# A change to a kernel

A Trainium2 kernel in raw Bass. Each change is traced through the code before it is run; then its result is given, and at the end why.

## The inputs

From the reference program:

~~~python
kernel_name = 'mk_gnn_resnorm_d2_gnn_r8_4a3870'
~~~

The reference program's inputs, by name, type and shape:

~~~text
x: float32 [12500, 64]
src: int32 [200000]
dst: int32 [200000]
edge_attr_32: float32 [200000, 32]
edge_type_8: int32 [200000]
L0_gnn_u: float32 [16, 32]
L0_gnn_W1: float32 [192, 64]
L0_gnn_b1: float32 [64]
L0_gnn_W2: float32 [160, 64]
L0_gnn_b2: float32 [64]
L1_gnn_fc_weight: float32 [8, 64, 64]
L1_gnn_attn_weight: float32 [8, 128, 1]
~~~

## The kernel

This version passes the check below. Parts that the changes do not touch are left out, as marked.

~~~python
import concourse.bass as bass
from concourse import mybir
from contextlib import ExitStack
import collections
F32 = mybir.dt.float32
BF16 = mybir.dt.bfloat16
I32 = mybir.dt.int32
ALU = mybir.AluOpType
ACT = mybir.ActivationFunctionType
AXX = mybir.AxisListType.X
P = 128
N = 12500
D = 64
DE = 32
R = 8
E = 200000
NB = -(-N // P)
NP = NB * P
NT = -(-E // P)
O = 8
# ... lines 21 to 23 left out
SO = -(-(NT + NB - 1) // (4 * O)) * 4
NS = SO * O
# ... lines 26 to 37 left out
assert NS >= NT + NB - 1 and NS % P == 0 and TO % Q == 0 and SO % Q == 0 and SO % G == 0
# ... lines 39 to 46 left out
def bank(ctx, nc, name, shape, dtype=F32):
    t = ctx.enter_context(nc.psum_tensor(name, [P, 512 if dtype is F32 else 1024], dtype))
# ... lines 49 to 80 left out
def phase_inputs(nc, A):
    with ExitStack() as ctx:
        sem = lambda n: ctx.enter_context(nc.semaphore(n))
        sb = lambda n, s, d: ctx.enter_context(nc.sbuf_tensor(n, s, d))
# ... lines 85 to 88 left out
        fct = A.rhs1[:, 0:R * D].rearrange("i (r c) -> i r c", c=D)
# ... lines 90 to 95 left out
        PART = [(0, 4), (4, QC)]
        pB = [[bank(ctx, nc, f"p_b{k}{h}", [P, b - a, 2 * D]) for h, (a, b) in enumerate(PART)] for k in range(2)]
# ... lines 98 to 103 left out
        block = ctx.enter_context(nc.Block())
# ... lines 105 to 107 left out
        def _(e):
# ... lines 109 to 126 left out
        def _(e):
# ... lines 128 to 147 left out
        def _(e):
# ... lines 149 to 163 left out
            for i, (q0, q1) in enumerate(CHUNKS):
                e.wait_ge(s_pb, i + 1)
                e.copy(pairs[:, q0:q0 + PART[0][1], :], pB[i % 2][0]).then_inc(s_be, 1)
        @block.tensor
        def _(e):
            e.wait_ge(s_wb, 32)
            for i, (q0, q1) in enumerate(CHUNKS):
# ... lines 171 to 174 left out
                for h, (a, b) in enumerate(PART):
                    for q in range(a, b):
                        last = e.matmul(pB[i % 2][h][:, q - a, :], xTB[:, q0 + q, :], A.W1b2[:, :], start=True, stop=True)
# ... lines 178 to 185 left out
        def _(e):
            done = Chain(e, s_v)
            def moved(i):
                q0, q1 = CHUNKS[i]
                e.wait_ge(s_pb, i + 1)
                e.tensor_copy(pairs[:, q0 + PART[1][0]:q1, :], pB[i % 2][1]).then_inc(s_bo, 1)
# ... lines 192 to 207 left out
            e.tensor_reduce(out=cnt[:, :], in_=gt[:, :, :].rearrange("p c k -> p (c k)"), axis=AXX, op=ALU.add).then_inc(s_cnt, 1)
# ... lines 209 to 229 left out
def phase_order(nc, A):
    with ExitStack() as ctx:
        sem = lambda n: ctx.enter_context(nc.semaphore(n))
        sb = lambda n, s, d: ctx.enter_context(nc.sbuf_tensor(n, s, d))
# ... lines 234 to 256 left out
        block = ctx.enter_context(nc.Block())
        flat = lambda a: a.rearrange("(c z) -> c z", z=1)
        @block.sync
        def _(e):
# ... lines 261 to 289 left out
        def _(e):
            bad = descends(e, A, "or_pool")
            with e.If(bad > 0):
# ... lines 293 to 296 left out
                with e.Fori(0, NTP) as t:
                    take(e, s_pos)
                    for k, (col, to, at) in enumerate(((0, flat(A.dst_s), posi), (1, A.srcT_s.rearrange("p (t z) -> (p t) z", z=1), posT),
# ... lines 300 to 302 left out
                        e.indirect_dma_start(out=to, in_=src, in_offset=None,
                                             out_offset=bass.IndirectOffsetOnAxis(ap=at[:, 0:1], axis=0)).then_inc(s_sc[k], 16)
        @block.vector
        def _(e):
            done = Chain(e, s_v)
            bad = descends(e, A, "or_dve")
            with e.If(bad > 0):
# ... lines 310 to 323 left out
                with e.Fori(0, NTP) as t:
# ... lines 325 to 328 left out
                    done(e.tensor_reduce(out=pos[:, :], in_=at[:, :], axis=AXX, op=ALU.add))
# ... lines 330 to 340 left out
        def _(e):
# ... lines 342 to 354 left out
        def _(e):
# ... lines 356 to 360 left out
def weave(*streams):
    streams = list(streams)
    while streams:
        for g in list(streams):
            if next(g, streams) is streams:
                streams.remove(g)
# ... lines 367 to 374 left out
def gathers(e, A, ring, table, idx, s_g, landed, used, summed, ping=None, echo=None, first=NT, free={}):
# ... lines 376 to 379 left out
    for t in range(NT):
# ... lines 381 to 385 left out
        if s >= RT and j in (2, 4, 6):
            e.wait_ge(summed, O * (s - RT + BEHIND - 1) + j)
        if j % 4 == 1 and t > first:
            e.wait_ge(echo, ECHO * ((t - first) // 4 + 1))
        e.indirect_dma_start(out=ring[:, place(t), :], out_offset=None, in_=table[:, :],
                             in_offset=bass.IndirectOffsetOnAxis(ap=idx[:, t:t + 1], axis=0)).then_inc(s_g[s % len(s_g)], 16)
# ... lines 392 to 401 left out
def phase_layer0(nc, A):
# ... lines 403 to 405 left out
    with ExitStack() as ctx:
        sem = lambda n: ctx.enter_context(nc.semaphore(n))
        sb = lambda n, s, d: ctx.enter_context(nc.sbuf_tensor(n, s, d))
        pb = lambda n, s: bank(ctx, nc, n, s)
        ring = sb("ring0", [P, RING, D], F32)
        OH = sb("oh0", [P, QO, O, P], F32)
        OHT = sb("oht0", [P, 2, O, P], BF16)
# ... lines 413 to 426 left out
        pM = ctx.enter_context(nc.psum_tensor("p0_m", [P, 4, 512], F32))
# ... lines 428 to 431 left out
        pT = pb("p0_t", [P, O, D])
        pS = [pb(f"p0_s{h}", [P, O, D]) for h in range(2)]
        pI = ctx.enter_context(nc.psum_tensor("p0_i", [P, 512], F32))
# ... lines 435 to 446 left out
        S = {n: sem("l0_" + n) for n in names}
# ... lines 448 to 453 left out
        block = ctx.enter_context(nc.Block())
        @block.sync
        def _(e):
# ... lines 457 to 475 left out
        def _(e):
            gathers(e, A, ring, A.Btab, idx, s_g, S["landed"], S["full"], S["acc"], S["ping"], S["echo"], EARLY, {XT0 // O: (T["a"], len(CHUNKS))})
        @block.scalar
        def _(e):
# ... lines 480 to 533 left out
            def relus(of):
                for s in range(QE):
                    attributes(s, of)
                for s in range(SO):
# ... lines 538 to 540 left out
                    if s % G == 0 and s + G < SO:
                        rows_loaded(e, A, drow, s_dr, S["oht"], s // G + 1)
                    if s and s + QE - 1 < SO:
# ... lines 544 to 552 left out
        def _(e):
# ... lines 554 to 622 left out
            for s in range(SO + 1):
                if s < SO:
                    e.reg_load(breg, A.brow[0:1, s * O:(s + 1) * O])
                    e.wait_ge(S["oht"], s + 1)
                    for j in range(O):
# ... lines 628 to 630 left out
                        e.matmul(parts(j), OHT[:, s % 2, j, :], A.A3[:, bass.ds(b, 1), :].rearrange("p a c -> p (a c)"),
# ... lines 632 to 646 left out
        def _(e):
# ... lines 648 to 653 left out
            def remainder(i):
# ... lines 655 to 658 left out
                for h in range(2):
                    ins = e.tensor_tensor(out=rA[:, i % 2, :, h, :], in0=pA[i % 2][h], in1=A3v[:, q0:q1, h, 0:D], op=ALU.subtract)
# ... lines 661 to 719 left out
            e.scalar_tensor_tensor(out=A.typT, in0=idx[:, :], scalar=float(R), in1=A.typT, op0=ALU.mult, op1=ALU.add).then_inc(T["ix"], 1)
# ... lines 721 to 734 left out
            def onehots(s):
                if s >= QO:
                    e.wait_ge(S["s"], s - QO + 1)
                e.tensor_tensor(out=OH[:, s % QO, :, :], in0=iota.unsqueeze(1).to_broadcast([P, O, P]),
                                in1=A.dstl[:, s * O:(s + 1) * O].unsqueeze(2).to_broadcast([P, O, P]),
                                op=ALU.is_equal)
                e.wait_ge(s_dr[s // G % 2], 16 * (s // G // 2 + 1))
                e.tensor_scalar(out=OHT[:, s % 2, :, :], in0=drow[:, s // G % 2, s % G, :, :], scalar1=A.kcol[:, 0:1], scalar2=None,
                                op0=ALU.is_equal).then_inc(S["oht"], 1)
            def summed(s, j):
                if s == 0 and j == 0:
                    e.wait_ge(T["zero"], 1)
                if j == 0:
                    e.wait_ge(S["s"], s + 1)
                if s or j:
                    e.wait_ge(S["acc"], s * O + j)
                b = e.snap(breg[j], min_val=0, max_val=NB)
                acc = A.acc0[:, bass.ds(b, 1), :]
                e.tensor_tensor(out=acc, in0=acc, in1=pS[s % 2][:, j:j + 1, :], op=ALU.add).then_inc(S["acc"], 1)
# ... lines 754 to 759 left out
            def added(s, j):
# ... lines 761 to 763 left out
                ins = e.tensor_tensor(out=pT[:, j:j + 1, :], in0=pT[:, j:j + 1, :], in1=full[:, bass.ds(t, 1), :], op=ALU.add)
# ... lines 765 to 767 left out
            onehots(0)
            for s in range(SO + 2):
                if s + 1 < SO:
                    onehots(s + 1)
                if s < SO:
                    if s:
                        e.wait_ge(S["msg"], s)
                    for h in range(2):
                        e.wait_ge(S[f"m{h}"], s + 1)
                        e.tensor_reduce(out=pT[:, h * H:(h + 1) * H, :], in_=half(h), axis=AXX, op=ALU.add).then_inc(T["dve"], 1)
                if s >= 2:
                    e.reg_load(breg, A.brow[0:1, (s - 2) * O:(s - 1) * O])
                if s < SO:
# ... lines 781 to 785 left out
                for j in range(O):
                    if s >= 2:
                        summed(s - 2, j)
                    if s < SO:
                        added(s, j)
def phase_mid(nc, A):
# ... lines 792 to 795 left out
    with ExitStack() as ctx:
        sem = lambda n: ctx.enter_context(nc.semaphore(n))
        sb = lambda n, s, d: ctx.enter_context(nc.sbuf_tensor(n, s, d))
# ... lines 799 to 805 left out
        Zst = sb("Z_stage", [P, ZR, 2, R, ZW], F32)
        Sst = sb("S_stage", [P, 2, QC, 2, 2 * R], F32)
        Spt = sb("S_parts", [P, 2, LNB, R, 4], BF16)
        b2 = sb("b2", [P, D], F32)
        brf = sb("block_row", [1, NS + 1], F32)
        awb = sb("aw_bcast", [P, R, 2 * D], F32)
        prod = sb("fc_aw", [P, 2, R, D], F32)
        rhsS = sb("rhs_s", [P, 4 * R], F32)
        fct = A.rhs1[:, 0:R * D].rearrange("i (r c) -> i r c", c=D)
# ... lines 815 to 819 left out
        turned = lambda k, n: pt[k % 2][:, 0:n * P].rearrange("p (q k) -> p q k", k=P)
        QS = [(0, 4), (4, QC)]
        pS = lambda k: pt[k][:, 3 * P:3 * P + (QS[k][1] - QS[k][0]) * 4 * R].rearrange("p (q c) -> p q c", c=4 * R)
        s_b2, s_pt, s_tc, s_w, s_o1, s_ln, s_sub, s_sq, s_var, s_root, s_x1 = (sem("mid_" + n) for n in (
            "b2 turned copied w2 o1 ln sub sq var root x1").split())
# ... lines 825 to 828 left out
        block = ctx.enter_context(nc.Block())
        Zv = A.Ztab.rearrange("(b p r) c -> p b (r c)", p=P, r=R)
# ... lines 831 to 836 left out
        use = {u: n for n, u in enumerate(USES)}
        @block.tensor
        def _(e):
            e.matmul(pz[0][0][:, 0:D], A.ones[0:1, :], A.b2row[0:1, :], start=True, stop=True).then_inc(s_b2, 1)
            def transposed(what, i, steps=(0, 1, 2)):
                n = use[what, i]
                for k in steps:
# ... lines 844 to 852 left out
                    for q in range(q0, q1):
                        b = i * LNB + 2 * q
                        src = (A.acc0 if what == "agg" else A.x1)[:, b:b + 2, :].rearrange("p b d -> p (b d)")
                        last = e.transpose(turned((3 * n + k) % 2, 3)[:, q - q0, :], src, A.ident[:, :])
# ... lines 857 to 870 left out
            def scores(i):
                e.wait_ge(s_tc, 3 * use["x1", i] + 3)
                if i == 0:
                    e.wait_ge(s_b2, 7)
                for k, (q0, q1) in enumerate(QS):
                    for q in range(q0, q1):
                        last = e.matmul(pS(k)[:, q - q0, :], x1T[:, i % 2, q, :], rhsS[:, :], start=True, stop=True)
                last.then_inc(s_ps, 1)
            def projected(i, q):
# ... lines 880 to 887 left out
                for h in range(2):
                    r = slice(h * D, (h + 1) * D)
                    last = e.matmul(pz[n % 2][h], x1T[r, i % 2, q, :], A.rhs1[r, 0:R * D], start=True, stop=True)
# ... lines 891 to 898 left out
            for i in range(NC):
                for q in range(QC):
                    projected(i, q)
                    if i == 0 and q == 1:
                        scores(0)
# ... lines 904 to 909 left out
                    if q == 5 and i + 1 < NC:
                        scores(i + 1)
        @block.scalar
        def _(e):
            e.dma_start(awb[:, :, :], A.aw_in.rearrange("r c z -> (r c z)").partition_broadcast(P)
                        .rearrange("p (r c) -> p r c", r=R)).then_inc(A.s_typ, 16)
# ... lines 916 to 918 left out
            def copied(what, i, steps=(0, 1, 2)):
# ... lines 920 to 926 left out
                for k in steps:
                    q0, q1 = T3[k]
                    e.wait_ge(s_pt, 3 * n + k + 1)
                    e.copy(to[:, i % 2, q0:q1, :], turned((3 * n + k) % 2, q1 - q0)).then_inc(s_tc, 1)
# ... lines 931 to 972 left out
        def _(e):
# ... lines 974 to 979 left out
            for half in range(2):
                e.wait_ge(s_b2, 5)
                for h in range(2):
                    r = slice(h * D, (h + 1) * D)
                    ins = e.tensor_reduce(out=rhsS[r, (2 * h + half) * R:(2 * h + half + 1) * R], in_=prod[r, half, :, :], axis=AXX, op=ALU.add)
# ... lines 985 to 988 left out
            def step(ins):
                nonlocal count
                count += 1
                ins.then_inc(s_ln, 1)
                return count
            def nodes(i):
# ... lines 995 to 999 left out
                for h in range(2):
                    ins = e.tensor_tensor(out=y.rearrange("p (q h) d -> p q h d", h=2)[:, :, h, :], in0=pw(i, h),
# ... lines 1002 to 1005 left out
                k = step(e.scalar_tensor_tensor(out=y, in0=y, scalar=0.0, in1=A.x1[:, blocks(i), :], op0=ALU.max, op1=ALU.add))
                yield
                e.wait_ge(s_ln, k)
                k = step(e.tensor_reduce(out=m, in_=y, axis=AXX, op=ALU.add))
# ... lines 1010 to 1016 left out
                else:
                    e.wait_ge(s_root, 1)
                e.tensor_reduce(out=v, in_=SQ[:, i % 2, :, :], axis=AXX, op=ALU.add).then_inc(s_var, 1)
                yield
                e.wait_ge(s_root, i + 2)
                k = step(e.reciprocal(out=v, in_=v))
                yield
                e.wait_ge(s_ln, k)
                e.tensor_tensor(out=A.x1[:, blocks(i), :], in0=y, in1=over(v), op=ALU.mult).then_inc(s_x1, 1)
            first, second = nodes(0), nodes(1)
            for k in (0, 0, 0, 0, 0, 0, 0, 1, 1, 1, 1, 1, 1, 1):
                next((first, second)[k], None)
            for i in range(NC):
                ahead = nodes(i + 2) if i + 2 < NC else iter(())
                for q in range(QC):
                    n = i * QC + q
                    e.wait_ge(s_z, n + 1)
                    if n >= ZR:
                        e.wait_ge(s_zd[n % ZR], 16 * (n // ZR))
                    e.tensor_copy(Zst[:, n % ZR, 0, :, 0:D], rel(pz[n % 2][0])).then_inc(s_zv, 1)
                    if q != 4:
                        next(ahead, None)
                    if q == QC - 1:
                        next(ahead, None)
                    if n == 2 * QC - 1:
                        e.wait_ge(s_cont, 1)
                        e.tensor_tensor(out=same[:, :], in0=brf[:, 1:NS + 1], in1=brf[:, 0:NS], op=ALU.is_equal).then_inc(s_cont, 1)
        @block.gpsimd
        def _(e):
            done = Chain(e, s_v)
            done(e.memset(Zst[:, :, :, :, D:D + 1], 1.0))
            done(e.memset(Spt[:, :, :, :, 3:4], 0.0))
            done(e.memset(A.S23[:, NB:NB + 1, :], 0.0))
            done(e.memset(brf[:, 0:1], -1.0))
            e.tensor_copy(brf[:, 1:NS + 1], A.brow[0:1, :]).then_inc(s_cont, 1)
            for i in range(NC):
                S = Sst[:, i % 2, :, :, :].rearrange("p q h c -> p (q h) c")
                src, dst = S[:, :, 0:R].unsqueeze(3), S[:, :, R:2 * R]
                ps = lambda k: Spt[:, i % 2, :, :, k:k + 1]
                pd = lambda k: A.S23[:, blocks(i), k * R:(k + 1) * R]
                e.wait_ge(s_se, i + 1)
                if i >= 2:
                    e.wait_ge(s_zp, QC * (i - 1))
                e.tensor_copy(ps(0), src)
                done(e.tensor_copy(pd(0), dst))
                e.tensor_tensor(out=src, in0=src, in1=ps(0), op=ALU.subtract)
                done(e.tensor_tensor(out=dst, in0=dst, in1=pd(0), op=ALU.subtract))
                e.tensor_copy(ps(1), src)
                done(e.tensor_copy(pd(1), dst))
                e.tensor_tensor(out=ps(2), in0=src, in1=ps(1), op=ALU.subtract)
                done(e.tensor_tensor(out=pd(2), in0=dst, in1=pd(1), op=ALU.subtract))
                e.sem_inc(s_pp, 1)
                for q in range(QC):
                    n = i * QC + q
                    if n >= ZR:
                        e.wait_ge(s_zd[n % ZR], 16 * (n // ZR))
                    e.tensor_copy(Zst[:, n % ZR, :, :, D + 1:D + 3],
                                  Spt[:, i % 2, 2 * q:2 * q + 2, :, :].bitcast(F32)).then_inc(s_zp, 1)
        @block.sync
        def _(e):
            for i, (q0, q1) in enumerate(CHUNKS):
                if i % 2 == 0:
                    e.dma_start(xT[:, q0:q1, :], A.xTA_in[:, q0:q1, :]).then_inc(A.s_xc[i], 16)
            for n in range(NQ):
                if n == QC:
                    e.dma_start(A.idx1[:, :], A.ix1_d).then_inc(s_ix, 16)
                    e.dma_start(A.typ1[:, :], A.typ_d).then_inc(s_ix, 16)
                    e.dma_start(A.trow[0:1, :, :].rearrange("a (c s) w -> a c (s w)", c=SC), A.rows_d[:, P:2 * P].unsqueeze(0)).then_inc(s_ix, 16)
                if n == 3 * QC:
                    e.wait_ge(s_cont, 2)
                    e.dma_start(A.cont_d.rearrange("(a k) -> a k", a=1), same[:, :]).then_inc(A.s_x, 16)
                if n == 4 * QC:
                    e.wait_ge(A.s_x, 32)
                    e.dma_start(A.cont1[:, :], A.cont_d.partition_broadcast(P)).then_inc(s_ix, 16)
                e.wait_ge(s_zv, n + 1)
                e.wait_ge(s_za, n + 1)
                e.wait_ge(s_zp, n + 1)
                e.dma_start(Zv[:, 2 * n:2 * n + 2, :], Zst[:, n % ZR, :, :, :].rearrange("p b r c -> p b (r c)")).then_inc(s_zd[n % ZR], 16)
            for k in range(ZR):
                e.wait_ge(s_zd[k], 16 * len(range(k, NQ, ZR)))
# ... lines 1097 to 1102 stand in the diff
        pb = lambda n, s: bank(ctx, nc, n, s)
        ring = sb("ring1", [P, RING, ZW], F32)
        ring_s = ring[:, :, :].bitcast(BF16)
        OH = sb("oh1", [P, QO, O, P], BF16)
        OHT = sb("oht1", [P, QT, O, P], BF16)
        drow = sb("drow1", [P, 2, G, O, P], BF16)
        OHe = sb("ohe", [P, 2, O, P], F32)
        OHx = sb("ohx", [P, 2, O, P], F32)
        idx, typ, cont = A.idx1, A.typ1, A.cont1
        trow, xrow = A.trow, A.xrow
        TY = sb("ty", [P, 3, O, R], BF16)
        pr = sb("prod", [P, O, 3 * R], F32)
        ev = sb("ev", [P, QV, O], F32)
        ms = sb("mslot", [P, O], F32)
        mr = sb("mrun", [P, QV * O + 1], F32)
        m3 = sb("m3", [P, 2, O, 3], BF16)
        rem = sb("mrem", [P, O], F32)
        fd = sb("fd", [P, QV, O], F32)
        ff = sb("ff", [P, QV, O], F32)
        md = sb("md", [P, O], F32)
        ed = sb("ed", [P, 2, O], F32)
        ex = sb("ex", [P, 2, O], F32)
        pX = ctx.enter_context(nc.psum_tensor("p1_x", [P, O, P], F32))
        pE = pb("p1_e", [P, O, 3 * R])
        iota = pb("p1_iota", [P, P])
        p_s = [[ctx.enter_context(nc.psum_tensor(f"p1_s{i}{h}", [P, 512], F32)) for h in range(2)] for i in range(2)]
        pS = [[t[:, 0:4 * (D + 1)].rearrange("p (j c) -> p j c", c=D + 1) for t in pair] for pair in p_s]
        pB = [pair[1][:, 512 - 3 * O:512].rearrange("p (j c) -> p j c", c=3) for pair in p_s]
        names = "oht e ev ohe x m3 b ed ohx s0 s acc dve ex ty landed".split()
        S = {n: sem("l1_" + n) for n in names}
        s_g = [sem(f"l1_g{q}") for q in range(4)]
        s_dr = [sem(f"l1_dr{q}") for q in range(2)]
        s_io = sem("l1_io")
        block = ctx.enter_context(nc.Block())
        @block.sync
        def _(e):
            for g in range(SO // G):
                rows_loaded(e, A, drow, s_dr, S["oht"], g)
        @block.gpsimd
        def _(e):
            gathers(e, A, ring, A.Ztab, idx, s_g, S["landed"], S["s"], S["acc"])
        @block.scalar
        def _(e):
            def weights(s):
                r, o = s % QV, s % 2
                e.wait_ge(S["ed"], s + 1)
                e.activation(ex[:, o, :], ed[:, o, :], ACT.Exp).then_inc(S["ex"], 1)
                e.activation(ff[:, r, :], fd[:, r, :], ACT.Exp)
                e.wait_ge(S["ex"], s + 1)
                for j in range(O):
                    ins = e.activation(OHx[:, o, j, :], OH[:, s % QO, j, :], ACT.Copy, scale=ex[:, o, j:j + 1])
                ins.then_inc(S["ohx"], 1)
            def scored(s):
                e.wait_ge(S["ev"], s + 1)
                for j in range(O):
# ... lines 1158 to 1166 stand in the diff
            breg = [e.alloc_register(f"l1pb{j}") for j in range(O)]
            treg = [e.alloc_register(f"l1pt{j}") for j in range(O)]
            ureg = [e.alloc_register(f"l1pu{j}") for j in range(O)]
            xreg = e.alloc_register("l1px")
            landed = e.alloc_register("l1pn")
            def scores(s):
                e.reg_load(breg, A.brow[0:1, s * O:(s + 1) * O])
                e.reg_load(treg, trow[0:1, s, :])
                e.reg_load(xreg, xrow[0:1, s, 0:1])
                e.reg_alu(landed, xreg, 0, ALU.max)
                e.wait_ge(S["oht"], s + 1)
                if s:
                    e.wait_ge(S["ev"], s)
                for j in range(O):
                    b = e.snap(breg[j], min_val=0, max_val=NB)
                    e.matmul(pE[:, j, :], OHT[:, s % QT, j, :], A.S23[:, bass.ds(b, 1), :], start=True, stop=False)
                    if j == 0:
                        e.wait_ge(S["landed"], e.snap(landed, min_val=1, max_val=TO))
                    t = e.snap(treg[j], min_val=0, max_val=RING - 1)
                    part = ring_s[:, bass.ds(t, 1), 2 * D + 2:2 * D + 5].rearrange("p a i -> p (a i)")
                    last = e.matmul(pE[:, j, :], A.ident_h[:, :], part.unsqueeze(2).to_broadcast([P, 3, R]), start=False, stop=True)
                last.then_inc(S["e"], 1)
            def turned(s):
                e.wait_ge(S["ohe"], s + 1)
                for j in range(O):
                    last = e.transpose(pX[:, j, :], OHe[:, s % 2, j, :], A.ident[:, :])
                last.then_inc(S["x"], 1)
            def spread(s):
                e.wait_ge(S["m3"], s + 1)
                for j in range(O):
                    last = e.matmul(pB[s % 2][:, j, :], OHT[:, s % QT, j, :], m3[:, s % 2, j, :], start=True, stop=True)
                last.then_inc(S["b"], 1)
            def summed(s, h):
                if h == 0:
                    e.reg_load(ureg, trow[0:1, s, :])
                    e.wait_ge(S["ohx"], s + 1)
                for j in range(4 * h, 4 * h + 4):
                    t = e.snap(ureg[j], min_val=0, max_val=RING - 1)
# ... lines 1205 to 1221 stand in the diff
            breg = [e.alloc_register(f"l1vb{j}") for j in range(O)]
            e.tensor_copy(iota, A.iota[:, 0:P]).then_inc(s_io, 1)
            done(e.memset(mr[:, :], 0.0))
            done(e.memset(A.acc1[:, :, :], 0.0))
            count = collections.Counter()
            def step(ins):
                count["dve"] += 1
                ins.then_inc(S["ty"], 1)
            def stepped():
                e.wait_ge(S["ty"], count["dve"])
            def onehots(s):
                e.tensor_tensor(out=OH[:, s % QO, :, :], in0=iota.unsqueeze(1).to_broadcast([P, O, P]),
                                in1=A.dstl[:, s * O:(s + 1) * O].unsqueeze(2).to_broadcast([P, O, P]), op=ALU.is_equal)
                e.tensor_tensor(out=TY[:, s % 3, :, :], in0=iota[:, 0:R].unsqueeze(1).to_broadcast([P, O, R]),
                                in1=typ[:, s * O:(s + 1) * O].unsqueeze(2).to_broadcast([P, O, R]), op=ALU.is_equal)
                e.wait_ge(s_dr[s // G % 2], 16 * (s // G // 2 + 1))
                e.tensor_scalar(out=OHT[:, s % QT, :, :], in0=drow[:, s // G % 2, s % G, :, :], scalar1=A.kcol[:, 0:1], scalar2=None,
                                op0=ALU.is_equal).then_inc(S["oht"], 1)
            def scores(s):
                e.wait_ge(S["e"], s + 1)
                e.wait_ge(S["oht"], s + 1)
                step(e.tensor_tensor(out=pr[:, :, :].rearrange("p s (a r) -> p s a r", r=R),
                                     in0=pE.rearrange("p s (a r) -> p s a r", r=R),
                                     in1=TY[:, s % 3, :, :].unsqueeze(2).to_broadcast([P, O, 3, R]), op=ALU.mult))
                stepped()
                e.tensor_reduce(out=ev[:, s % QV, :], in_=pr[:, :, :], axis=AXX, op=ALU.add).then_inc(S["ev"], 1)
            def maxima(s):
                r = s % QV
                run, last = mr[:, r * O + 1:(r + 1) * O + 1], mr[:, r * O:(r + 1) * O]
                now = cont[:, s * O:(s + 1) * O]
                part = lambda i: m3[:, s % 2, :, i:i + 1]
                if r == 0:
                    step(e.tensor_copy(mr[:, 0:1], mr[:, QV * O:QV * O + 1]))
                e.wait_ge(S["x"], s + 1)
                step(e.tensor_reduce(out=ms[:, :], in_=pX[:, :, :], axis=AXX, op=ALU.max))
                yield
                stepped()
                step(e.tensor_tensor_scan(out=run, data0=now, data1=ms[:, :], initial=mr[:, r * O:r * O + 1], op0=ALU.mult, op1=ALU.max))
                yield
                stepped()
                step(e.tensor_copy(part(0), run.unsqueeze(2)))
                step(e.tensor_tensor(out=fd[:, r, :], in0=last, in1=now, op=ALU.mult))
                yield
                stepped()
                step(e.tensor_tensor(out=rem[:, :].unsqueeze(2), in0=run.unsqueeze(2), in1=part(0), op=ALU.subtract))
                step(e.tensor_tensor(out=fd[:, r, :], in0=fd[:, r, :], in1=run, op=ALU.subtract))
                yield
                stepped()
                step(e.tensor_copy(part(1), rem[:, :].unsqueeze(2)))
                yield
                stepped()
                e.tensor_tensor(out=part(2), in0=rem[:, :].unsqueeze(2), in1=part(1), op=ALU.subtract).then_inc(S["m3"], 1)
            def sums(s):
                e.reg_load(breg, A.brow[0:1, s * O:(s + 1) * O])
                for j in range(O):
                    if j == 0:
                        e.wait_ge(S["s0"], s + 1)
                    elif j == 4:
                        e.wait_ge(S["s"], s + 1)
                    if s or j:
                        e.wait_ge(S["acc"], s * O + j)
                    b = e.snap(breg[j], min_val=0, max_val=NB)
                    acc = A.acc1[:, bass.ds(b, 1), :]
                    e.scalar_tensor_tensor(out=acc, in0=acc, scalar=ff[:, s % QV, j:j + 1], in1=pS[s % 2][j // 4][:, j % 4:j % 4 + 1, :],
                                           op0=ALU.mult, op1=ALU.add).then_inc(S["acc"], 1)
                    yield
            def shifted(s):
                e.wait_ge(S["b"], s + 1)
                step(e.tensor_reduce(out=md[:, :], in_=pB[s % 2], axis=AXX, op=ALU.add))
                stepped()
                e.scalar_tensor_tensor(out=ed[:, s % 2, :], in0=ev[:, s % QV, :], scalar=0.0, in1=md[:, :],
                                       op0=ALU.max, op1=ALU.subtract).then_inc(S["ed"], 1)
# ... lines 1294 to 1307 stand in the diff
    with ExitStack() as ctx:
        sem = lambda n: ctx.enter_context(nc.semaphore(n))
        sb = lambda n, s, d: ctx.enter_context(nc.sbuf_tensor(n, s, d))
        Y = sb("Yo", [P, NB, D], F32)
        SQ = sb("SQo", [P, 2, LNB, D], F32)
        den = sb("den", [P, NB, 1], F32)
        mean = bank(ctx, nc, "po_mean", [P, CH, LNB])
        rstd = bank(ctx, nc, "po_rstd", [P, CH, LNB])
        var = sb("var_o", [P, CH, LNB], F32)
        s_raw, s_y, s_mean, s_sub, s_sq, s_var, s_root, s_rs, s_out, s_oa, s_od = (sem("out_" + n) for n in (
            "raw y mean sub sq var root rstd out out_act dma").split())
        HV = 8
        block = ctx.enter_context(nc.Block())
        LAST = N - (NB - 1) * P
        sl = lambda i: slice(i * LNB, (i + 1) * LNB)
        over = lambda st: st.unsqueeze(2).to_broadcast([P, LNB, D])
        @block.gpsimd
        def _(e):
            e.wait_ge(s_mean, 2)
            for i in range(1, CH):
                e.tensor_tensor(out=Y[:, sl(i), :], in0=A.acc1[:, sl(i), 0:D], in1=den[:, sl(i), :].to_broadcast([P, LNB, D]),
                                op=ALU.mult).then_inc(s_raw, 1)
                e.wait_ge(s_raw, i)
                e.tensor_tensor(out=Y[:, sl(i), :], in0=Y[:, sl(i), :], in1=A.x1[:, sl(i), :], op=ALU.add).then_inc(s_y, 1)
        @block.vector
        def _(e):
            e.tensor_scalar(out=den[:, :, :], in0=A.acc1[:, 0:NB, D:D + 1], scalar1=1e-20, scalar2=None, op0=ALU.max).then_inc(s_mean, 1)
            e.wait_ge(s_mean, 1)
            e.reciprocal(out=den[:, :, :], in_=den[:, :, :]).then_inc(s_mean, 1)
            e.wait_ge(s_mean, 2)
            e.tensor_tensor(out=Y[:, sl(0), :], in0=A.acc1[:, sl(0), 0:D], in1=den[:, sl(0), :].to_broadcast([P, LNB, D]),
                            op=ALU.mult).then_inc(s_mean, 1)
            e.wait_ge(s_mean, 3)
            e.tensor_tensor(out=Y[:, sl(0), :], in0=Y[:, sl(0), :], in1=A.x1[:, sl(0), :], op=ALU.add).then_inc(s_mean, 1)
            def centred(i):
                if i:
                    e.wait_ge(s_y, i)
                else:
                    e.wait_ge(s_mean, 4)
                e.tensor_reduce(out=mean[:, i, :], in_=Y[:, sl(i), :], axis=AXX, op=ALU.add).then_inc(s_mean, 1)
            def subtracted(i):
                e.wait_ge(s_mean, i + 5)
                e.scalar_tensor_tensor(out=Y[:, sl(i), :], in0=over(mean[:, i, :]), scalar=-1.0 / D, in1=Y[:, sl(i), :],
                                       op0=ALU.mult, op1=ALU.add).then_inc(s_sub, 1)
            def varied(i):
                e.wait_ge(s_sq, i + 1)
                e.tensor_reduce(out=var[:, i, :], in_=SQ[:, i % 2, :, :], axis=AXX, op=ALU.add).then_inc(s_var, 1)
            def inverted(i):
                e.wait_ge(s_root, i + 1)
                e.reciprocal(out=rstd[:, i, 0:HV], in_=var[:, i, 0:HV]).then_inc(s_rs, 1)
                e.reciprocal(out=var[:, i, HV:], in_=var[:, i, HV:]).then_inc(s_rs, 1)
            def scaled(i):
                e.wait_ge(s_rs, 2 * i + 1)
                of = slice(i * LNB, i * LNB + HV)
                e.tensor_tensor(out=A.x1[:, of, :], in0=Y[:, of, :], in1=rstd[:, i, 0:HV].unsqueeze(2).to_broadcast([P, HV, D]),
                                op=ALU.mult).then_inc(s_out, 1)
            centred(0)
            subtracted(0)
            for i in range(CH):
                if i + 1 < CH:
                    centred(i + 1)
                varied(i)
                if i + 1 < CH:
                    subtracted(i + 1)
                inverted(i)
                scaled(i)
        @block.scalar
        def _(e):
            def squared(i):
                e.wait_ge(s_sub, i + 1)
                if i >= 2:
                    e.wait_ge(s_var, i - 1)
                e.activation(SQ[:, i % 2, :, :], Y[:, sl(i), :], ACT.Square).then_inc(s_sq, 1)
            def rooted(i):
                e.wait_ge(s_var, i + 1)
                e.activation(var[:, i, :], var[:, i, :], ACT.Sqrt, scale=1.0 / D, bias=A.epsb[:, 0:1]).then_inc(s_root, 1)
            def scaled(i):
                e.wait_ge(s_rs, 2 * i + 2)
                for k in range(HV, LNB):
                    ins = e.activation(A.x1[:, i * LNB + k, :], Y[:, i * LNB + k, :], ACT.Copy, scale=var[:, i, k:k + 1])
# ... lines 1388 to 1395 left out
        def _(e):
# ... lines 1397 to 1404 left out
class Arrays:
    pass
def build(nc, A):
    with ExitStack() as ctx:
        sb = lambda n, s, d, c=ctx: c.enter_context(nc.sbuf_tensor(n, s, d))
# ... lines 1410 to 1423 left out
        A.rhs1 = sb("rhs1", [P, R * (D + 2)], F32)
# ... lines 1425 to 1433 left out
        A.xrow = A.tabs[64:65, 0:SO * WX].rearrange("a (s w) -> a s w", w=WX)
# ... lines 1435 to 1440 left out
        A.s_typ = ctx.enter_context(nc.semaphore("typ_loaded"))
        A.s_xc = [ctx.enter_context(nc.semaphore(f"x_chunk{i}")) for i in range(len(CHUNKS))]
        A.s_x = ctx.enter_context(nc.semaphore("x_loaded"))
# ... lines 1444 to 1449 left out
        A.S23 = sb("S23", [P, NB + 1, 3 * R], BF16)
# ... lines 1451 to 1457 left out
def kernel(**inputs):
# ... lines 1459 to 1510 left out
    A.Ztab = dr("Ztab", (NP * R, ZW), F32)
# ... lines 1512 to 1514 left out
~~~

## The check

Each version is built for the chip and then run in the instruction-level simulator with its race detector on. The run must end, and the outputs must be finite and agree with the reference within bounds. A version can fail by a data race, a semaphore race, a deadlock, NaN or inf, wrong values, a read of memory that it has not written, or a refusal by the build. The simulator fills memory that was never written with NaN and refuses most reads of bytes that still belong to an earlier tile.

## Change 1, to the kernel above

~~~diff
--- before.py
+++ after.py
@@ -1097,6 +1097,7 @@
             e.wait_ge(s_ix, 64)
 def phase_layer1(nc, A):
     QO, QT, QV = 7, 5, 4
+    END = SO - 6
     with ExitStack() as ctx:
         sem = lambda n: ctx.enter_context(nc.semaphore(n))
         sb = lambda n, s, d: ctx.enter_context(nc.sbuf_tensor(n, s, d))
@@ -1158,9 +1159,11 @@
                     ins = e.activation(OHe[:, s % 2, j, :], OH[:, s % QO, j, :], ACT.Relu, scale=ev[:, s % QV, j:j + 1])
                 ins.then_inc(S["ohe"], 1)
             for s in range(SO + 2):
+                if s >= END:
+                    weights(s - 2)
                 if s < SO:
                     scored(s)
-                if s >= 2:
+                if 2 <= s < END:
                     weights(s - 2)
         @block.tensor
         def _(e):
@@ -1205,17 +1208,31 @@
                     last = e.matmul(pS[s % 2][h][:, j % 4, :], OHx[:, s % 2, j, :], ring[:, bass.ds(t, 1), 0:D + 1], start=True, stop=True)
                 last.then_inc(S["s" if h else "s0"], 1)
             scores(0)
-            for s in range(SO + 3):
-                if 1 <= s <= SO:
+            for s in range(END):
+                if s:
+                    turned(s - 1)
+                scores(s + 1)
+                if s >= 3:
+                    summed(s - 3, 0)
+                if s:
+                    spread(s - 1)
+                if s >= 3:
+                    summed(s - 3, 1)
+            for s in range(END, SO + 2):
+                if s <= SO:
                     turned(s - 1)
                 if s + 1 < SO:
                     scores(s + 1)
-                if s >= 3:
-                    summed(s - 3, 0)
-                if 1 <= s <= SO:
+                if s == END:
+                    for h in range(2):
+                        summed(s - 3, h)
+                if s < SO:
+                    summed(s - 2, 0)
+                if s <= SO:
                     spread(s - 1)
-                if s >= 3:
-                    summed(s - 3, 1)
+                if s >= SO:
+                    summed(s - 2, 0)
+                summed(s - 2, 1)
         @block.vector
         def _(e):
             done = Chain(e, S["dve"])
@@ -1294,14 +1311,23 @@
             e.wait_ge(s_io, 1)
             onehots(0)
             onehots(1)
-            for s in range(SO + 4):
+            for s in range(END):
+                scores(s)
+                onehots(s + 2)
+                weave(*([maxima(s - 1)] if s else []), *([sums(s - 4)] if s >= 4 else []))
+                if s >= 2:
+                    shifted(s - 2)
+            for s in range(END, SO + 3):
+                if s == END:
+                    for _ in sums(s - 4):
+                        pass
+                if s < SO + 2:
+                    shifted(s - 2)
                 if s < SO:
                     scores(s)
                 if s + 2 < SO:
                     onehots(s + 2)
-                weave(*([maxima(s - 1)] if 1 <= s <= SO else []), *([sums(s - 4)] if s >= 4 else []))
-                if 2 <= s < SO + 2:
-                    shifted(s - 2)
+                weave(*([maxima(s - 1)] if s <= SO else []), sums(s - 3))
 def phase_out(nc, A):
     LNB = 14
     CH = NB // LNB
~~~

### Trace

1. The hunks in order:
 - `END = SO - 6` is added to `phase_layer1`.
 - Scalar: from `s >= END`, `weights(s - 2)` comes before `scored(s)`. It touches `ex`, `ff`, `OHx`, `OHe` and the semaphores ed, ev, ex, ohx, ohe.
 - Tensor: the body below END keeps its order. The tail `range(END, SO + 2)` runs `summed` with a lag of 2 instead of 3, with `summed(s - 3, ·)` once at END. It touches the banks `p_s[i][h]`, `pX`, `pE` and the semaphores x, e, b, s0, s.
 - Vector: the body below END keeps its order. The tail moves `shifted` to the front and gives `sums` a lag of 3, with `sums(s - 4)` once at END. It touches `acc1`, `pS`, `pB`, `m3`, `ed`.

2. Constants. NB = 98 and NT = ceil(200000/128) = 1563, so NT+NB-1 = 1660. Then SO = ceil(1660/32)*4 = 208 and END = 202. The rings are QO 7, QT 5, QV 4.

3. Coverage.
 - Scalar: s=201 gives `weights(199)`, and s=202..209 gives 200..207. `scored` covers 0..207.
 - Tensor: s=201 gives `turned(200)`, `scores(202)`, `summed(198)`, `spread(200)`. s=202 gives `turned(201)`, `scores(203)`, `summed(199)` whole, `summed(200,0)`, `spread(201)`, `summed(200,1)`. s=207 gives `turned(206)`, `summed(205)`, `spread(206)`. s=208 gives `turned(207)`, `spread(207)`, then `summed(206)`. s=209 gives `summed(207)`.
 - Vector: s=201 gives `scores(201)`, `onehots(203)`, `maxima(200)`, `sums(197)`, `shifted(199)`. s=202 gives `sums(198)`, `shifted(200)`, `scores(202)`, `onehots(204)`, `maxima(201)` with `sums(199)`. s=209 gives `shifted(207)` and `sums(206)`, and s=210 gives `sums(207)`.
 Every index occurs once and in rising order, so the semaphore counts still match their slots.

4. Can the join at s=202 deadlock? Vector `sums(198)` wants s0 and s at 199, raised by tensor s=201. That iteration needs ohx 199 (from ed 199, vector s=200) and m3 201 (vector s=201). `shifted(200)` wants b 201, raised by `spread(200)` at tensor s=201. `scores(202)` wants e 203, also tensor s=201. Tensor `scores(203)` waits for ev 203, which vector raises before its weave. `summed(199)` wants ohx 200 from `shifted(199)`, and `summed(200,0)` wants ohx 201 from `weights(200)` after `shifted(200)`. `spread(201)` wants m3 202 from the weave. In that weave `sums(199)` wants s0 and s at 200, and tensor gives both before `spread(201)`. No cycle closes.

5. A middle tail trip and the end. At s=205 vector `shifted(203)` needs `spread(203)` from tensor 204. `sums(202)` needs `summed(202,1)`, also tensor 204, which follows `spread(203)` on m3 204 from vector 204. At s=208 `maxima(207)` needs `turned(207)`, and `sums(205)` needs tensor 207. Vector 209 needs b 208 from tensor 208. All of these are available. The gathers wait on S["s"] and S["acc"], which the tail now reaches no later relative to each `scores`. Part of `gathers` is left out, but its semaphores are no later than before.

6. Is the accumulator in `pS` overwritten before it is read? `summed` waits only on ohx. The chain is `shifted(s)` → ed → `weights(s)` → ohx → `summed(s,0)`. Before the change `sums(s-2)` preceded `shifted(s)`. In the tail `sums(198)` precedes `shifted(200)` through the extracted loop, and `sums(199)` precedes `shifted(201)`. The byte reuse stays covered, as does the `OHx` reuse, since `sums(s-2)` waited on S["s"].

7. Other rings.
 - `ed[0]`: `shifted(200)` overwrites what `weights(198)` read. `sums(198)` waited on s0 199, which follows ohx.
 - `m3`: `maxima(201)` overwrites slot 1 of `spread(199)`, whose b 200 was waited for by `shifted(199)`.
 - `OHT`: `onehots(204)` takes slot 4 from 199, and b 200 was waited for.
 - `OH`: 204%7 = 1, previously 197, whose `weights` ended before `summed(197)`.
 - `ff`: `weights(202)` follows `shifted(202)`, long after `sums(198)`.
 - `pX`: `turned(201)` follows `spread(200)` on tensor, and m3 201 comes after the `pX` reduction of `maxima(200)`.
 These close.

8. PSUM banks. `p_s[i][h]` is a [P, 512] fp32 tensor, exactly one 2 KiB bank. `pB` is `pair[1][:, 512 - 3 * O:512]`, columns 488..511 of the same bank that holds `pS[i][1]` in columns 0..259. So `spread(k)` writes bank `p_s[k%2][1]`, and `sums(k)` for j = 4..7 reads `p_s[k%2][1]`. The question is whether two such accesses can now be open together.

9. Before END: vector s weaves `maxima(s-1)` with `sums(s-4)`, and that m3 increment releases `spread(s-1)`. The indices s-1 and s-4 have different parity, so the banks differ. `shifted(s-2)` reads bank s%2, where `summed(s-4,1)` wrote, but `sums(s-4)` waited for S["s"] first. The layout is separated in the main loop.

10. In the tail: vector s weaves `maxima(s-1)` with `sums(s-3)`, and s-1 and s-3 have equal parity. At s=202 `spread(201)` writes `p_s[1][1]` and `sums(199)` reads `p_s[1][1]` in j = 4..7. `weave` alternates: maxima has five yields and then ends on its sixth piece, while `sums` yields after each j. The vector order is M1 j0 M2 j1 M3 j2 M4 j3 M5 j4 M6 j5 j6 j7. M6 carries `.then_inc(S["m3"], 1)`.

11. What holds `spread(201)` back? Its only wait is `e.wait_ge(S["m3"], s + 1)`, 202, met by M6. Before it tensor has `summed(200,0)`, waiting on ohx 201, which hangs on `shifted(200)` and on no part of `sums(199)`. Nothing printed in `spread` or between the tail's calls waits for S["acc"]. So after M6 tensor may write columns 488..511 of `p_s[1][1]` while vector still has j5, j6, j7 (S["acc"] 1598..1600) reading columns 65..259 of that bank. The bytes are disjoint, so values are not overwritten. But the Trainium skill (PSUM — Partial Sum Buffer) states that a TensorE write and a VectorE read in one bank and quadrant collide even on disjoint columns, and asks for guarding by bank. Both span 128 partitions.

12. Would timing hide it? After `shifted(200)` scalar does two Exps and eight copies of 128 elements. Vector meanwhile does `scores`, two 1024-element one-hot compares, a 1024-element reduce, and eleven small woven operations up to M6. `summed(200,0)` is therefore probably done before M6, leaving `spread(201)` ready to start as j5 starts. The same pairing recurs each trip: s=203 has `spread(202)` with `sums(200)` on `p_s[0][1]`, and s=208 has `spread(207)` with `sums(205)`.

13. Remaining bank pairs. `summed(200,1)` writes `p_s[0][1]` while `sums(199)` reads `p_s[1][*]`, which is apart. `shifted(201)` reads `p_s[1][1]` at vector 203, while tensor is at `summed(200,1)` on `p_s[0][1]` or `summed(201,0)` on `p_s[1][0]`, apart. `shifted(200)` reads `p_s[0][1]` beside `summed(199)` on `p_s[1]`, apart.

14. Weighing. Coverage, semaphore counts, deadlock and byte reuse hold. One fault stands: with the lag of `sums` cut from 4 to 3, `spread(s-1)` and the last reads of `sums(s-3)` share a bank with no ordering, first at s=202. The forecast is a PSUM bank conflict. The remaining chance of passing lies in the check not pairing disjoint columns of one bank.

Verdict before the run: it fails with a data race (chance of passing: 14 in 100).

### Result

The version failed with a data race.

~~~text
PsumBankConflict: PSUM bank conflict (core 0): DVE READ(p1_s11) and the earlier PE WRITE(p1_s11) both use PSUM bank 7, partitions 0-31, and nothing orders them: the earlier instruction is PE instruction #12973 and engine DVE is only synchronized with PE instructions through #12961.
Prior Instruction I-141634 :  PE Matmult out=[dt.float32@p1_s11_set+509:[[512, 128], [1, 3]]] in=[dt.bfloat16@m3_set+45:[[48, 128], [1, 3]], dt.bfloat16@oht1_set+1920:[[5120, 128], [1, 128]]] start_tensor_calc=True stop_tensor_calc=True tile_size=(128, 128) tile_position=(0, 0)  update:S[l1_b]++1
Current Instruction I-168273 : DVE TensorScalarPtr out=[dt.float32@XA_set:R[DVE_tmp_168271][[12771, 128], [1, 65]]] in=[dt.float32@XA_set:R[DVE_tmp_168271][[12771, 128], [1, 65]], dt.float32@ff_set+29:[[32, 128], [1, 1]], dt.float32@p1_s11_set+65:[[512, 128], [1, 65]]] op0=AluOpType.mult reverse0=False op1=AluOpType.add reverse1=False apply_transpose=False is_tensor_scalar_addr=False is_scalar_tensor_tensor=True is_tensor_tensor_scan=False negate_second_output=False  update:S[l1_acc]++1
~~~

## Trying a fix

Step 11 found it. PE #12973, at `p1_s11_set+509`, is the last matmul (j = 7) of `spread(201)`. DVE reads column 65 with `ff_set+29`, so it is j = 5 of `sums(199)`. DVE's wait covers PE only through #12961.

~~~diff
--- before.py
+++ after.py
@@ -1230,4 +1230,5 @@
                     summed(s - 2, 0)
                 if s <= SO:
+                    e.wait_ge(S["acc"], O * (s - 2))
                     spread(s - 1)
                 if s >= SO:
~~~

At s = 202 the wait is for 1600, the last increment of `sums(199)`; at s = 208 it is for 1648, the end of `sums(205)`. Those sums need only `summed(s - 3, 1)`, already issued, and the woven `maxima(s - 1)` needs only `turned(s - 1)`, so no deadlock closes. The increments come from DVE in order. `shifted` still follows through b. The remaining risk is a hidden fault in left-out lines or a later bank pair. Chance of passing: 90 in 100.

The patched version passed the check.

With this one wait added, the checker finds no unordered bank pair in the tail; the patched version was not run on a chip. It cures the fault, giving up the overlap of `spread(s - 1)` with the last reads of `sums(s - 3)`. The forecast's "need only `summed(s - 3, 1)`" is false: `sums` also waits on s0 and acc. So is "needs only `turned(s - 1)`": `maxima` also waits on ty.

## Why change 1 failed

The rule is bank × quadrant exclusion even at disjoint columns, as the message and the Trainium skill's PSUM page have it. A chip overlapping the two would raise PSUM_COLLISION and mostly misread.

In the passing kernel, tensor trip s issued `spread(s - 1)` before `summed(s - 3, 1)`, so the reads of `sums(s - 3)` from j = 4 on, which wait on `S["s"]`, were ordered after it. The tail issues `summed(199, 1)` before `spread(201)`.

The trace in hindsight. The forecast was right, and by the real cause. Steps 10 and 11 decided it, and they hold.

Step 13 is false in "or `summed(201,0)` on `p_s[1][0]`": those matmuls wait for ohx 202, which depends on ed 202, incremented after `shifted(201)` has read `pB`. Its last pair is false too: tensor issues `summed(199)` after `scores(203)`, which waits for ev 203, and vector raises that only after `shifted(200)`, so the two are never open together. The banks stay apart all the same.

Step 9 gave parity alone for `spread(s-1)` beside `sums(s-4)`; the pair s-1 and s-3 is held by `spread` preceding `summed(s-3,1)`, which it left out.

Step 12 rests on guessed timing, and step 5 partly on left-out `gathers` lines. The result settles the doubt in step 14: the checker does pair disjoint columns of one bank. The patched version supplies the wait on `S["acc"]` that step 11 found missing.

To carry over. When a change shortens the lag of a PSUM consumer or reorders its producers, list every tensor that shares each bank, and check that semaphores still order every two accesses by different engines to one bank and quadrant, whatever their columns.
